# A change to a kernel

A Trainium2 kernel in raw Bass. Each change is traced through the code before it is run; then its result is given, and at the end why.

## The inputs

From the reference program:

~~~python
kernel_name = 'mk_gnn_resnorm_d1_gnn_r8_773865'
_drawn_inputs = setup_inputs
def setup_inputs(seed: int=0):
    np.random.seed(seed)
    _w = jnp.asarray
    def _rec_inputs():
        import jax
        import jax.numpy as jnp
        _gk = jax.random.key(seed)
        x = -0.0003713 + 1 * jax.random.normal(jax.random.fold_in(_gk, 1), (12500, 256), jnp.float32)
        src = jax.random.randint(jax.random.fold_in(_gk, 2), (200000,), 0, 12500, jnp.int32)
        dst = jax.random.randint(jax.random.fold_in(_gk, 3), (200000,), 0, 12500, jnp.int32)
        _o = jnp.argsort(dst, stable=True)
        src = src[_o]
        dst = dst[_o]
        edge_weight = jax.random.uniform(jax.random.fold_in(_gk, 12), (200000,), jnp.float32, 0.0, 0.999998)
        return (x, src, dst, edge_weight)
    x, src, dst, edge_weight = _rec_inputs()
    def _L0_gnn_setup():
        import jax, jax.numpy as jnp
        import numpy as np
        N_NODES = 6250
        N_EDGES = 100000
        IN_DIM, HID_DIM, OUT_DIM, N_HEADS = (256, 256, 64, 4)
        ATT_DIM = OUT_DIM * 2 + 1
        key = jax.random.key(seed)
        ks = jax.random.split(key, 8)
        s = 0.05
        return {'x': jax.random.normal(ks[0], (N_NODES, IN_DIM), dtype=jnp.float32), 'idx': jax.random.randint(ks[1], (2, N_EDGES), 0, N_NODES, dtype=jnp.int32), 'elem': jax.random.uniform(ks[2], (N_EDGES,), dtype=jnp.float32), 'W1': jax.random.normal(ks[3], (N_HEADS, IN_DIM, HID_DIM), dtype=jnp.float32) * s, 'b1': jnp.zeros((N_HEADS, HID_DIM), jnp.float32), 'W2': jax.random.normal(ks[4], (N_HEADS, HID_DIM, OUT_DIM), dtype=jnp.float32) * s, 'b2': jnp.zeros((N_HEADS, OUT_DIM), jnp.float32), 'A1': jax.random.normal(ks[5], (N_HEADS, ATT_DIM, ATT_DIM), dtype=jnp.float32) * s, 'ab1': jnp.zeros((N_HEADS, ATT_DIM), jnp.float32), 'A2': jax.random.normal(ks[6], (N_HEADS, ATT_DIM, 1), dtype=jnp.float32) * s, 'ab2': jnp.zeros((N_HEADS, 1), jnp.float32)}
    _L0_gnn_all = _L0_gnn_setup()
    _L0_gnn_in = {k: v for k, v in _L0_gnn_all.items() if k in ('W1', 'b1', 'W2', 'b2', 'A1', 'ab1', 'A2', 'ab2')}
    del _L0_gnn_all
    return {'x': x, 'src': src, 'dst': dst, 'edge_weight': edge_weight, 'L0_gnn_W1': _L0_gnn_in['W1'], 'L0_gnn_b1': _L0_gnn_in['b1'], 'L0_gnn_W2': _L0_gnn_in['W2'], 'L0_gnn_b2': _L0_gnn_in['b2'], 'L0_gnn_A1': _L0_gnn_in['A1'], 'L0_gnn_ab1': _L0_gnn_in['ab1'], 'L0_gnn_A2': _L0_gnn_in['A2'], 'L0_gnn_ab2': _L0_gnn_in['ab2']}
def setup_inputs(seed=0):
    import zlib
    import numpy as np
    out = dict(_drawn_inputs(seed))
    spreads = {'L0_gnn_b1': (0.0, 0.1),
     'L0_gnn_b2': (0.0, 0.1),
     'L0_gnn_ab1': (0.0, 0.8),
     'L0_gnn_ab2': (0.0, 2.0)}
    factors = {'edge_weight': 8.0, 'L0_gnn_A1': 8.0, 'L0_gnn_A2': 8.0}
    for name, (base, spread) in spreads.items():
        noise = np.random.default_rng([zlib.crc32(name.encode()), seed]).standard_normal(out[name].shape)
        drawn = base * np.exp(spread * noise) if base else spread * noise
        out[name] = jnp.asarray(drawn.astype(out[name].dtype))
    for name, factor in factors.items():
        out[name] = (out[name] * factor).astype(out[name].dtype)
    return out
~~~

## The kernel

This version passes the check below. Parts that the changes do not touch are left out, as marked.

~~~python
from contextlib import ExitStack
import concourse.bass as bass
from concourse import mybir
ALU = mybir.AluOpType
ACT = mybir.ActivationFunctionType
F32 = mybir.dt.float32
I32 = mybir.dt.int32
BF16 = mybir.dt.bfloat16
AX_X = mybir.AxisListType.X
def gnn_layer(nc, x, src, dst, weight, W1, b1, W2, b2, A1, ab1, A2, ab2, out):
    N, D = x.shape
    E = src.shape[0]
    H, _, HID = W1.shape
    DO = W2.shape[2]
    AT = 2 * DO + 1
    P = 128
    WN = 125
    W = N // WN
    GROUPS = W // 4
    EP = 125
    EC = E // EP
    CPI = EC // GROUPS
    SUBS = 4
    LOT = CPI // SUBS
    CH = 4
    CHUNKS = LOT // CH
    assert N == WN * W and E == EP * EC and CPI * GROUPS == EC and CHUNKS * CH * SUBS == CPI
    ZW = H * AT
    HF = DO + 1
    QW = ZW + H * HF
    HALF = 2 * AT
    SB = 4
    RING = 16
    SPB = RING // SB
    NT = (E + W * (P - 1)) // P
    NT = -(-NT // RING) * RING
    NSB = NT // SB
    BODIES = NT // RING
    KC = D // P
    MC = H * HID // P
    NG = 4 * WN
    HI, LO = 16, 8
    HCOL = P // HI
    HB = 32
    assert HI <= W <= HI * LO and EC % (2 * HB) == 0
    EPS = 1e-5
    LOW = -1e30
    qf_table = nc.dram_tensor("qf_table", (N, QW), F32, kind="Internal").ap()
    p_table = nc.dram_tensor("p_table", (N, 3 * ZW), BF16, kind="Internal").ap()
    records = nc.dram_tensor("records", (P * NT, 4), F32, kind="Internal").ap()
    shift_rows = nc.dram_tensor("shift_rows", (NSB, H), F32, kind="Internal").ap()
    ctx = ExitStack()
    with ctx:
        def sb(name, shape, dt=F32):
            return ctx.enter_context(nc.sbuf_tensor(name, shape, dt))
        def sem(name):
            return ctx.enter_context(nc.semaphore(name))
# ... lines 58 to 64 left out
        before = sb("before", [P, P], BF16)
# ... lines 66 to 78 left out
        shift = sb("shift", [P, SPB, H])
# ... lines 80 to 85 left out
        win_pack = sb("win_pack", [1, NSB], I32)
        psum = ctx.enter_context(nc.psum_tensor("psum", [P, 8, 512], F32))
# ... lines 88 to 91 left out
        def carve(n):
            used[0] += n
            return acc[:, used[0] - n:used[0]]
# ... lines 95 to 125 left out
        def carve_z(n):
            used_z[0] += n
            return z[:, used_z[0] - n:used_z[0]]
# ... lines 129 to 151 left out
        z_t = z[:, :].rearrange("p (t n) -> p t n", t=RING)
# ... lines 153 to 171 left out
        s_passed = sem("s_passed")
# ... lines 173 to 200 left out
        s_start = sem("s_start")
        s_win = [sem(f"s_win{n}") for n in range(2)]
        s_win_ready = sem("s_win_ready")
        s_rec = sem("s_rec")
        s_onehot = sem("s_onehot")
        s_oht_mm = sem("s_oht_mm")
        s_oht = sem("s_oht")
        s_z_mm = sem("s_z_mm")
        s_z_ev = sem("s_z_ev")
        s_z_zero = sem("s_z_zero")
        s_gather = [sem(f"s_gather{n}") for n in range(RING)]
        s_dot = sem("s_dot")
        s_e_bias = sem("s_e_bias")
        s_e_leaky = sem("s_e_leaky")
        s_bias_mask = sem("s_bias_mask")
        s_head_max = sem("s_head_max")
        s_drop = sem("s_drop")
        s_decay = sem("s_decay")
        s_decayed = sem("s_decayed")
        s_shift_all = sem("s_shift_all")
        s_tmax = sem("s_tmax")
        s_tmax_t = sem("s_tmax_t")
        s_diag = sem("s_diag")
        s_max_b = sem("s_max_b")
        s_shift = sem("s_shift")
        s_esh = sem("s_esh")
        s_w = sem("s_w")
        s_wf = sem("s_wf")
        s_wf_last = sem("s_wf_last")
        s_agg = sem("s_agg")
        s_acc = sem("s_acc")
        s_c_x = [sem(f"s_c_x{n}") for n in range(2)]
        s_c_shifts = sem("s_c_shifts")
        s_c_const = sem("s_c_const")
        s_c_last = sem("s_c_last")
        s_c_diff = sem("s_c_diff")
        s_c_exp = sem("s_c_exp")
        s_c_onehot = sem("s_c_onehot")
# ... lines 239 to 250 left out
        CG = 5
        CGROUPS = W // CG
        CR = 4
        SC = next(NSB // n for n in range(1, NSB) if NSB % n == 0 and NSB // n <= P)
        KS = NSB // SC
        assert CGROUPS * CG == W and CGROUPS % CR == 0
        used_c = [0, 0]
        def carve_c(n, arena):
            used_c[arena] += n
            return (z, rec_all)[arena][:, used_c[arena] - n:used_c[arena]]
# ... lines 261 to 281 left out
        N_W = 16 * (KC + MC + 2 * H + 5 + 2)
        N_EDGE = 13
        N_PARTS = 7
        N_TAB_STEPS = 15
        N_EMPTY = -(-NT * 4 // (SB * 4 * 16))
        N_TAB = -(-NT // 512)
        def live(i, k, off):
            return not isinstance(i, int) or 0 <= i * SPB + k + off < NSB
        def since(eng, semaphore, count):
            if not (isinstance(count, int) and count <= 0):
                eng.wait_ge(semaphore, count)
        def loop(eng, n, body):
            body(0)
            with eng.Fori(1, n) as g:
                body(g)
        def group_at(g):
            return slice(g, g + 1) if isinstance(g, int) else bass.ds(g, 1)
        def live_c(i, k, off):
            return not isinstance(i, int) or 0 <= i * CR + k + off < CGROUPS
        def finish_pipeline(eng, step):
            for k in range(CR):
                step(0, k)
            with eng.Fori(1, CGROUPS // CR) as i:
                for k in range(CR):
                    step(i, k)
            step(CGROUPS // CR, 0)
            step(CGROUPS // CR, 1)
        def win_at(pack, j):
            return nc.s_assert_within((pack // (1 << 7 * j)) % 128 if j else pack % 128, 0, W - 1,
                                      skip_runtime_bounds_check_because="the table is clipped at W - 1")
        def pipeline(eng, step):
            step(-1, 2)
            step(-1, 3)
            for k in range(SPB):
                step(0, k)
            with eng.Fori(1, BODIES - 1) as i:
                for k in range(SPB):
                    step(i, k)
            for k in range(SPB):
                step(BODIES - 1, k)
            step(BODIES, 0)
            step(BODIES, 1)
        @block.sync
        def _(sp):
            sp.dma_start(src_i[0:EP, :], src.rearrange("(p c) -> p c", p=EP)).then_inc(s_edges, 16)
            sp.dma_start(weight_f[0:EP, :], weight.rearrange("(p c) -> p c", p=EP)).then_inc(s_edges, 16)
            sp.dma_start(dst_i[0:EP, :], dst.rearrange("(p c) -> p c", p=EP)).then_inc(s_edges, 16)
            for k in range(KC):
                sp.dma_start(w1_s[:, k, :, :], W1[:, k * P:(k + 1) * P, :].rearrange("h p n -> p h n")).then_inc(s_weights, 16)
            sp.wait_ge(s_const, 2)
            for m in range(MC):
                h, c = m // (HID // P), m % (HID // P)
                sp.dma_start(w2_s[:, m, (h % 2) * DO:(h % 2 + 1) * DO], W2[h, c * P:(c + 1) * P, :]).then_inc(s_weights, 16)
            for h in range(H):
                for u in range(2):
                    sp.dma_start(ad_s[(h % 2) * DO:(h % 2 + 1) * DO, h // 2, u, (h % 2) * AT:(h % 2 + 1) * AT],
                                 A1[h, u * DO:(u + 1) * DO, :]).then_inc(s_weights, 16)
            sp.dma_start(ab1_b, ab1.rearrange("(a h) n -> a (h n)", a=1).to_broadcast([P, ZW])).then_inc(s_weights, 16)
            sp.dma_start(a2_b[:, :], A2.rearrange("(a h) n b -> a (h n b)", a=1).to_broadcast([P, ZW])).then_inc(s_weights, 16)
            sp.dma_start(ab2_b[:, :], ab2.rearrange("(a h) n -> a (h n)", a=1).to_broadcast([P, H])).then_inc(s_weights, 16)
            sp.dma_start(a_row[0:1, :], A1[:, 2 * DO, :].rearrange("(a h) n -> a h n", a=1)).then_inc(s_weights, 16)
            sp.dma_start(b1_s, b1.rearrange("h (c p) -> p (h c)", p=P), allow_slow_non_contiguous=True).then_inc(s_weights, 16)
            for q in range(2):
# ... lines 345 to 347 left out
            EW = SB * 4 * 16
# ... lines 349 to 355 left out
            def load_x(g):
                since(sp, s_xt_mm, g)
                sp.dma_start(x_rows[0:WN, :, :], x_g[group_at(g), :, :, :].rearrange("a p w n -> (a p) w n")).then_inc(s_x, 16)
            def store(g):
                for w in range(4):
                    sp.wait_ge(s_p_lo, g * 4 + w + 1)
                    sp.dma_start(p_g[group_at(g), w, :, :].rearrange("a p n -> (a p) n"), p_out[0:WN, w % 2, :]).then_inc(s_p_st[w % 2], 16)
                    sp.wait_ge(s_q_ev, g * 4 + w + 1)
                    sp.wait_ge(s_t_ev, g * 4 + w + 1)
                    sp.dma_start(qf_g[group_at(g), w, :, :].rearrange("a p n -> (a p) n"), qf_out[0:WN, w % 2, :]).then_inc(s_qf_st[w % 2], 16)
            def group(g):
                load_x(g + 1)
                store(g)
# ... lines 369 to 375 left out
            for slot in range(2):
                for r in range(3):
                    sp.dma_start(p_win[WN + r:WN + r + 1, slot, :], a_parts[0:1, :]).then_inc(s_a_rows, 16)
            sp.wait_ge(s_a_rows, 16 * 6)
            sp.wait_ge(s_tab_step, N_TAB_STEPS)
# ... lines 381 to 388 left out
            with sp.Fori(0, W // 2) as g:
                for v in range(2):
                    done = sp.value_load(end_prev[0:1, bass.ds(g * 2 + v, 1)], min_val=1, max_val=NT + 1)
                    sp.wait_ge(s_z_mm, done)
                    sp.dma_start(p_win[0:WN, v, :], p_w[bass.ds(g, 1), v, :, :].rearrange("a p n -> (a p) n")).then_inc(s_win[v], 16)
                    sp.wait_ge(s_win[v], g * 16 + 16)
                    sp.sem_inc(s_win_ready, 1)
            x_c = x.rearrange("(g w p) n -> g p w n", w=CG, p=WN)
            sp.wait_ge(s_acc, NT)
            sp.wait_ge(s_shift_all, NSB)
            sp.dma_start(shift_rows.rearrange("(a s) h -> a (s h)", a=1), shift_flat[0:1, :]).then_inc(s_c_shifts, 16)
            sp.wait_ge(s_c_shifts, 16)
            sp.dma_start(c_shift[0:SC, :, :], shift_rows.rearrange("(k s) h -> s k h", s=SC),
                         allow_slow_non_contiguous=True).then_inc(s_c_shifts, 16)
            def load(i, k):
                if live_c(i, k, 0):
                    g = i * CR + k
                    since(sp, s_c_add, g - 1)
                    sp.dma_start(c_x[0:WN, k % 2, :, :], x_c[group_at(g), :, :, :].rearrange("a p w n -> (a p) w n")).then_inc(s_c_x[k % 2], 16)
# ... lines 408 to 411 left out
        def _(pool):
# ... lines 413 to 443 left out
            R = rec_src[0:EP, :].rearrange("p (c n) -> p c n", n=4)
            RB = rec_src[0:EP, :].bitcast(BF16).rearrange("p (c n) -> p c n", n=8)
# ... lines 446 to 461 left out
            def scatter(g):
                for s in range(SUBS):
                    pool.wait_ge(s_at, g * 2 * SUBS + 2 * s + 2)
                    pool.sem_inc(s_passed, 1)
                    for c in range(LOT):
                        pool.indirect_dma_start(
                            out=records, out_offset=bass.IndirectOffsetOnAxis(ap=pos_at[0:EP, s, c:c + 1], axis=0),
                            in_=rec_out[0:EP, s, 4 * c:4 * c + 4], in_offset=None, compute_op=ALU.bypass).then_inc(s_scat[s], 16)
            loop(pool, GROUPS, scatter)
            pool.wait_ge(s_start, 1)
            rec_b = rec[:, :, :].bitcast(BF16)
            def step(i, k):
                def tile(off, j):
                    return i * RING + (k + off) * SB + j
                def take_records():
                    o = (k + 2) % SPB * SB
                    if isinstance(i, int) and (i, k) == (0, 2):
                        pool.wait_ge(s_rec_all, 16)
                    if live(i, k, -2):
                        pool.wait_ge(s_tmax, i * SPB + k - 1)
                    pool.tensor_copy(rec[:, o:o + SB, :], rec_words[:, bass.ds(tile(2, 0), SB), :]).then_inc(s_rec, 1)
                    pool.wait_ge(s_rec, i * SPB + k + 3)
                    pool.tensor_tensor(bias_mask[:, o:o + SB, :], ab2_b[:, :].unsqueeze(1).to_broadcast([P, SB, H]),
                                       rec_b[:, o:o + SB, 5:6].to_broadcast([P, SB, H]), ALU.add).then_inc(s_bias_mask, 1)
                def keep_shift():
                    pool.wait_ge(s_shift, i * SPB + (k - 1))
                    pool.sem_inc(s_passed, 1)
                    pool.tensor_copy(shift_all[:, bass.ds(i * SPB + (k - 2), 1), :].rearrange("p a h -> p (a h)"),
                                     shift[:, (k - 2) % SPB, :]).then_inc(s_shift_all, 1)
                def gather(j):
                    slot = ((k + 1) * SB + j) % RING
                    if j == 0:
                        pool.wait_ge(s_rec, i * SPB + k + 2)
                    if live(i, k, -3):
                        pool.wait_ge(s_agg, tile(-3, j) + 1)
                    pool.sem_inc(s_passed, 1)
                    pool.memset(z_t[:, slot, ZW:QW], 0.0).then_inc(s_z_zero, 1)
                    pool.wait_ge(s_z_zero, tile(1, j) + 1)
                    pool.wait_ge(s_z_ev, tile(1, j) + 1)
                    pool.sem_inc(s_passed, 1)
                    pool.indirect_dma_start(
                        out=z_t[:, slot, :], out_offset=None, in_=qf_table,
                        in_offset=bass.IndirectOffsetOnAxis(ap=rec[:, slot, 3:4].bitcast(I32), axis=0),
                        compute_op=ALU.add).then_inc(s_gather[slot], 16)
                def weight_last():
                    zf = z_t[:, ((k - 1) * SB + SB - 1) % RING, ZW:QW].rearrange("p (h f) -> p h f", f=HF)
                    pool.wait_ge(s_w, i * SPB + k)
                    pool.sem_inc(s_passed, 1)
                    pool.tensor_tensor(zf[:, :, 0:DO], zf[:, :, 0:DO], zf[:, :, DO:HF].to_broadcast([P, H, DO]), ALU.mult)\
                        .then_inc(s_wf_last, 1)
                if live(i, k, 2):
                    take_records()
                if live(i, k, 1):
                    gather(0)
                if live(i, k, -2):
                    keep_shift()
                if live(i, k, 1):
                    gather(1)
                if live(i, k, -1):
                    weight_last()
                if live(i, k, 1):
                    gather(2)
                if live(i, k, 1):
                    gather(3)
            pipeline(pool, step)
            pool.wait_ge(s_acc, NT)
            pool.wait_ge(s_shift_all, NSB)
            pool.memset(c_eps, EPS).then_inc(s_c_const, 1)
            pool.iota(c_id, [[SC, KS]], base=0, channel_multiplier=1, allow_small_or_imprecise_dtypes=True).then_inc(s_c_const, 1)
            def add_x(i, k):
                if live_c(i, k, 0):
                    g = i * CR + k
                    pool.wait_ge(s_c_y, g + 1)
                    pool.wait_ge(s_c_x[k % 2], i * (8 * CR) + (k // 2 + 1) * 16)
                    pool.sem_inc(s_passed, 1)
                    pool.tensor_tensor(c_y[0:WN, k, :, :], c_y[0:WN, k, :, :], c_x[0:WN, k % 2, :, :], ALU.add).then_inc(s_c_add, 1)
            finish_pipeline(pool, add_x)
        @block.tensor
        def _(pe):
# ... lines 541 to 543 left out
            def count_windows(g):
                for b in range(2):
                    pe.wait_ge(s_hist_oh, g * 2 + b + 1)
                    for c in range(0, HB, HCOL):
                        mm = pe.matmul(psum[:, 0, 0:HCOL * LO], hi_oh[0:EP, b, c:c + HCOL, :].rearrange("p c n -> p (c n)"),
                                       lo_oh[0:EP, b, c:c + HCOL, :].rearrange("p c n -> p (c n)"),
                                       start=False, stop=False, skip_group_check=True)
                    mm.then_inc(s_hist, 1)
# ... lines 552 to 557 left out
            def prefix(g, q):
                n = g * (CPI // CH) + q
                pe.wait_ge(s_oh, n + 1)
                since(pe, s_carry, n)
                o = psum[:, q % 2, :]
                for c in range(CH):
                    oh = win_oh[0:EP, q % 2, c, :]
                    pe.matmul(o[:, (c + 1) * W:(CH + 1) * W].rearrange("p (c w) -> p c w", w=W), ones_b[0:EP, :],
                              oh.unsqueeze(1).to_broadcast([EP, CH - c, W]), start=(c == 0), stop=False, skip_group_check=True)
                    mm = pe.matmul(o[:, c * W:(c + 1) * W], before[0:EP, :], oh, start=False, stop=(c == CH - 1),
                                   skip_group_check=True)
                mm.then_inc(s_count, 1)
            def hidden(g, m):
                since(pe, s_h_ev, g * MC + max(m - 1, 0))
                if m == 0:
                    pe.wait_ge(s_xt, g * KC + KC)
                    since(pe, s_q_ev, g * 4)
                h, c = m // (HID // P), m % (HID // P)
                for k in range(KC):
                    mm = pe.matmul(psum[:, 2 + m % 2, 0:NG], w1_s[:, k, h, c * P:(c + 1) * P], x_t[:, k, :],
                                   start=(k == 0), stop=(k == KC - 1))
                mm.then_inc(s_h_mm, 1)
            def feats(g, q):
                if q:
                    pe.wait_ge(s_f_ev, g * 2 + 1)
                for m in range(MC // 2 * q, MC // 2 * (q + 1)):
                    pe.wait_ge(s_h_ev, g * MC + m + 1)
                    mm = pe.matmul(psum[:, 4, 0:NG], w2_s[:, m, :], h_t[:, m, :], start=(m == MC // 2 * q),
                                   stop=(m == MC // 2 * (q + 1) - 1))
                mm.then_inc(s_f_mm, 1)
# ... lines 588 to 633 left out
            pe.sem_inc(s_z_mm, 1)
            def z_parts(t, slot, w):
                pe.wait_ge(s_win_ready, w + 1)
                for half in range(2):
                    for part in range(3):
                        mm = pe.matmul(psum[:, slot % 2 * 2 + half, 0:HALF], onehot_t[:, slot % (RING // 2), :],
                                       p_flat[:, bass.ds((w % 2) * (3 * ZW) + (part * ZW + half * HALF), HALF)],
                                       start=(part == 0), stop=(part == 2))
                mm.then_inc(s_z_mm, 1)
            def step(i, k):
                def tile(off, j):
                    return i * RING + (k + off) * SB + j
                def sum_up(off, j):
                    t, slot = tile(off, j), ((k + off) * SB + j) % RING
                    if j == SB - 1:
                        pe.wait_ge(s_wf_last, i * SPB + (k + off) + 1)
                    else:
                        pe.wait_ge(s_wf, (i * SPB + (k + off)) * (SB - 1) + (j + 1))
                    since(pe, s_acc, t - 1)
                    pe.matmul(psum[:, 4 + slot % 2, 0:H * HF], onehot[:, slot, :], z_t[:, slot, ZW:QW], start=True, stop=True)\
                      .then_inc(s_agg, 1)
                def hidden_src(j):
                    slot = ((k + 1) * SB + j) % RING
                    w = win_at(pack, j)
                    if j == 0:
                        pe.wait_ge(s_oht, i * SPB + k + 2)
                    since(pe, s_z_ev, tile(1, j) - 1)
                    z_parts(tile(1, j), slot, w)
                def turn():
                    pe.wait_ge(s_onehot, i * SPB + k + 3)
                    if live(i, k, 1):
                        pe.wait_ge(s_oht, i * SPB + k + 2)
                    for j in range(SB):
                        mm = pe.transpose(psum[:, 6, j * P:(j + 1) * P], onehot[:, ((k + 2) * SB + j) % RING, :], ident[:, :])
                    mm.then_inc(s_oht_mm, 1)
                def max_t():
                    pe.wait_ge(s_tmax, i * SPB + k)
                    pe.transpose(psum[0:H, 7, 0:P], tile_max[:, (k - 1) % SPB, :], ident[:, :]).then_inc(s_tmax_t, 1)
                def max_to_all():
                    pe.wait_ge(s_diag, i * SPB + k)
                    pe.matmul(psum[:, 7, P:P + H], ones_f[0:H, :], max_diag[:, (k - 1) % SPB, :], start=True, stop=True)\
                      .then_inc(s_max_b, 1)
                if live(i, k, 1):
                    pack = pe.value_load(win_pack[0:1, bass.ds(i * SPB + (k + 1), 1)], min_val=0, max_val=(1 << 28) - 1)
                if live(i, k, -2):
                    sum_up(-2, 1)
                if live(i, k, 1):
                    hidden_src(0)
                if live(i, k, -1):
                    max_t()
                if live(i, k, -2):
                    sum_up(-2, 2)
                if live(i, k, 1):
                    hidden_src(1)
                if live(i, k, -1):
                    max_to_all()
                if live(i, k, -2):
                    sum_up(-2, 3)
                if live(i, k, 1):
                    hidden_src(2)
                if live(i, k, -1):
                    sum_up(-1, 0)
                if live(i, k, 2):
                    turn()
                if live(i, k, 1):
                    hidden_src(3)
            pipeline(pe, step)
            pe.wait_ge(s_c_pick, KS)
            for k in range(KS):
                mm = pe.matmul(psum[:, 0, 0:W * H], ones_f[0:SC, :], c_pick[0:SC, k, :, :].rearrange("p w h -> p (w h)"),
                               start=(k == 0), stop=(k == KS - 1))
            mm.then_inc(s_c_factor, 1)
        @block.scalar
        def _(act):
            act.wait_ge(s_weights, N_W)
            def group(g):
                act.wait_ge(s_xt_mm, g + 1)
                since(act, s_h_mm, g * MC)
                for c in range(KC):
                    act.activation(x_t[:, c, :], psum[:, [7, 4][c], 0:NG], ACT.Copy).then_inc(s_xt, 1)
                since(act, s_f_mm, g * 2)
                for m in range(MC):
# ... lines 716 to 721 left out
                for w in range(4):
                    n = g * 4 + w
                    act.wait_ge(s_p_ev, n + 1)
                    since(act, s_p_st[w % 2], g * 32 + w // 2 * 16)
                    act.activation(p_out[0:WN, w % 2, 0:ZW], p_f[0:WN, :], ACT.Copy).then_inc(s_p_hi, 1)
                    act.wait_ge(s_q_mm, n + 1)
                    since(act, s_qf_st[w % 2], g * 32 + w // 2 * 16)
                    act.activation(qf_out[0:WN, w % 2, 0:ZW].rearrange("p (q n) -> p q n", q=2), psum[0:WN, 2:4, 0:HALF],
                                   ACT.Copy).then_inc(s_q_ev, 1)
                    act.wait_ge(s_p_rest, n + 1)
                    act.activation(p_out[0:WN, w % 2, ZW:2 * ZW], p_f[0:WN, :], ACT.Copy).then_inc(s_p_mid, 1)
            loop(act, GROUPS, group)
            act.wait_ge(s_start, 1)
            def step(i, k):
                def tile(off, j):
                    return i * RING + (k + off) * SB + j
                def weight(off, j):
                    slot = ((k + off) * SB + j) % RING
                    act.wait_ge(s_w, i * SPB + (k + off) + 1)
                    for h in range(H):
                        o = ZW + h * HF
                        op = act.activation(z_t[:, slot, o:o + DO], z_t[:, slot, o:o + DO], ACT.Copy, scale=z_t[:, slot, o + DO:o + HF])
                    op.then_inc(s_wf, 1)
                def take_hidden(j):
                    slot = ((k + 1) * SB + j) % RING
                    act.wait_ge(s_z_mm, tile(1, j) + 2)
                    if live(i, k, -3):
                        act.wait_ge(s_agg, tile(-3, j) + 1)
                    act.activation(z_t[:, slot, 0:ZW].rearrange("p (q n) -> p q n", q=2),
                                   psum[:, slot % 2 * 2:slot % 2 * 2 + 2, 0:HALF], ACT.Copy).then_inc(s_z_ev, 1)
                def exps():
                    o, kk = (k - 1) % SPB * SB, (k - 1) % SPB
                    act.wait_ge(s_esh, i * SPB + k)
                    act.activation(z_t[:, o:o + SB, ZW:QW].rearrange("p t (h f) -> p t h f", f=HF)[:, :, :, DO],
                                   e_sh[:, o:o + SB, :], ACT.Exp).then_inc(s_w, 1)
                    act.wait_ge(s_drop, i * SPB + k)
                    act.activation(decay[:, kk, :], drop[:, kk, :], ACT.Exp).then_inc(s_decay, 1)
                def take_turned():
                    o = k % 2 * SB
                    act.wait_ge(s_oht_mm, i * SPB + k + 3)
                    if live(i, k, 0):
                        act.wait_ge(s_z_mm, tile(0, SB - 1) + 2)
                    act.activation(onehot_t[:, o:o + SB, :].rearrange("p t n -> p (t n)"), psum[:, 6, :], ACT.Copy).then_inc(s_oht, 1)
                if live(i, k, -2):
                    weight(-2, 2)
                if live(i, k, 1):
                    take_hidden(0)
                if live(i, k, 1):
                    take_hidden(1)
                if live(i, k, -1):
                    exps()
                if live(i, k, -1):
                    weight(-1, 0)
                if live(i, k, 1):
                    take_hidden(2)
                if live(i, k, -1):
                    weight(-1, 1)
                if live(i, k, 2):
                    take_turned()
                if live(i, k, 1):
                    take_hidden(3)
            pipeline(act, step)
            act.wait_ge(s_c_diff, 1)
            act.activation(c_exp[0:SC], c_shift[0:SC], ACT.Exp).then_inc(s_c_exp, 1)
            act.wait_ge(s_c_const, 2)
            o_c = out.rearrange("(g w p) n -> g p w n", w=CG, p=WN)
            def scale(i, k):
                g = i * CR + k
                if live_c(i, k, -1):
                    b = (k - 1) % CR
# ... lines 792 to 805 left out
        def _(dve):
            R = rec_src[0:EP, :].rearrange("p (c n) -> p c n", n=4)
# ... lines 808 to 833 left out
            def edge_onehot(g, c, b):
                return dve.tensor_tensor(win_oh[0:EP, b, :, :],
                                         edge_win[0:EP, bass.ds(g * CPI + c, CH)].unsqueeze(2).to_broadcast([EP, CH, W]),
                                         iota_win[0:EP, :, :], ALU.is_equal)
            def count_windows(g):
                for b in range(2):
                    since(dve, s_hist, g * 2 + b)
                    for oh, digit, n in ((hi_oh, edge_hi, HI), (lo_oh, edge_lo, LO)):
                        op = dve.tensor_tensor(oh[0:EP, b, :, :],
                                               digit[0:EP, bass.ds((g * 2 + b) * HB, HB)].unsqueeze(2).to_broadcast([EP, HB, n]),
                                               iota_win[0:EP, 0:1, 0:n].to_broadcast([EP, HB, n]), ALU.is_equal)
                    op.then_inc(s_hist_oh, 1)
            loop(dve, EC // (2 * HB), count_windows)
            dve.wait_ge(s_hist, EC // HB + 1)
            dve.wait_ge(s_masks, 3 + HCOL)
            dve.tensor_tensor(by_col, psum[:, 0, 0:HCOL * LO].rearrange("p (c n) -> p c n", c=HCOL), same_col, ALU.mult).then_inc(s_fold, 1)
            dve.wait_ge(s_fold, 1)
            dve.tensor_reduce(by_lo, by_col.rearrange("p c n -> p n c"), AX_X, ALU.add).then_inc(s_fold, 1)
            dve.wait_ge(s_fold, 2)
            dve.tensor_tensor(by_hi, same_hi, by_lo.unsqueeze(1).to_broadcast([P, HI, LO]), ALU.mult).then_inc(s_fold, 1)
            dve.wait_ge(s_fold_mm, 1)
            dve.tensor_copy(counts[:, :], psum[:, 1, 0:W]).then_inc(s_base, 1)
            dve.wait_ge(s_base, 1)
            dve.tensor_scalar(sizes_i[:, :], counts[:, :], float(P - 1), None, ALU.add).then_inc(s_base, 1)
            dve.wait_ge(s_base, 2)
            dve.tensor_scalar(sizes_i[:, :], sizes_i[:, :], -P, None, ALU.bitwise_and).then_inc(s_base, 1)
            dve.wait_ge(s_base, 3)
            dve.tensor_copy(sizes[:, :], sizes_i[:, :]).then_inc(s_tab_step, 1)
            dve.wait_ge(s_tab_step, 1)
            dve.tensor_tensor_scan(ends[:, :], ones_f[:, 0:W], sizes[:, :], 0.0, ALU.mult, ALU.add).then_inc(s_base, 1)
            dve.wait_ge(s_base, 4)
            dve.tensor_tensor(count_t[:, 1, CH * W:(CH + 1) * W], ends[:, :], sizes[:, :], ALU.subtract).then_inc(s_tab_step, 1)
# ... lines 866 to 868 left out
            def picked(g, s, q):
                n = s * CHUNKS + q
                return g * (SUBS * (CHUNKS + 3)) + (n + 1 + n // CHUNKS * 3)
            def sort_onehot(g, s, q):
                n = g * (CPI // CH) + s * CHUNKS + q
                since(dve, s_count, n)
                since(dve, s_pos, picked(g, s, q - 2))
                edge_onehot(g, s * LOT + q * CH, q % 2).then_inc(s_oh, 1)
            def sort_pick(g, s, q):
# ... lines 878 to 881 left out
                dve.tensor_tensor(count_t[:, q % 2, :].rearrange("p (c w) -> p c w", w=W),
                                  psum[:, q % 2, 0:(CH + 1) * W].rearrange("p (c w) -> p c w", w=W),
                                  count_t[:, (q + 1) % 2, CH * W:].unsqueeze(1).to_broadcast([P, CH + 1, W]), ALU.add).then_inc(s_carry, 1)
                dve.wait_ge(s_carry, n + 2)
                for c in range(CH):
# ... lines 887 to 891 left out
            def sort_places(g, s):
# ... lines 893 to 901 left out
                dve.scalar_tensor_tensor(out=pos_at[0:EP, s, :], in0=pos_p[0:EP, :], scalar=float(NT), in1=pos_t[0:EP, :],
                                         op0=ALU.mult, op1=ALU.add).then_inc(s_at, 1)
                dve.tensor_copy(rec_out[0:EP, s, :].bitcast(I32),
                                rec_src[0:EP, bass.ds((g * CPI + s * LOT) * 4, LOT * 4)].bitcast(I32)).then_inc(s_at, 1)
            pf = p_f[0:WN, :]
            def p_sum(g, w):
                n, b = g * 4 + w, w % 2
                dve.wait_ge(s_p_mm, n + 1)
                since(dve, s_p_lo, n)
                dve.tensor_tensor(pf.rearrange("p (q n) -> p q n", q=2), psum[0:WN, 5:7, 0:HALF],
                                  ab1_b[0:WN, :].rearrange("p (q n) -> p q n", q=2), ALU.add).then_inc(s_p_ev, 1)
                dve.wait_ge(s_t_mm, n + 1)
                since(dve, s_qf_st[b], g * 32 + w // 2 * 16)
                dve.tensor_copy(qf_out[0:WN, b, ZW:QW].rearrange("p (h f) -> p h f", f=HF)[:, :, 0:DO],
                                psum[0:WN, 7, 0:H * DO].rearrange("p (h f) -> p h f", h=H)).then_inc(s_t_ev, 1)
            def p_rest(g, w):
                n, b = g * 4 + w, w % 2
                dve.wait_ge(s_p_hi, n + 1)
                dve.tensor_tensor(pf, pf, p_out[0:WN, b, 0:ZW], ALU.subtract).then_inc(s_p_rest, 1)
            def p_last(g, w):
                n, b = g * 4 + w, w % 2
                dve.wait_ge(s_p_mid, n + 1)
                dve.wait_ge(s_p_rest, n + 1)
                dve.tensor_tensor(p_out[0:WN, b, 2 * ZW:3 * ZW], pf, p_out[0:WN, b, ZW:2 * ZW], ALU.subtract).then_inc(s_p_lo, 1)
            beside = {10: [(p_sum, 0)], 11: [(p_rest, 0)], 12: [(p_last, 0), (p_sum, 1)], 13: [(p_rest, 1)],
                      14: [(p_last, 1), (p_sum, 2)], 15: [(p_rest, 2), (p_last, 2), (p_sum, 3), (p_rest, 3), (p_last, 3)]}
            def group(g):
                for n in range(SUBS * CHUNKS + 1):
                    if n < SUBS * CHUNKS:
                        sort_onehot(g, n // CHUNKS, n % CHUNKS)
                    if n:
                        sort_pick(g, (n - 1) // CHUNKS, (n - 1) % CHUNKS)
                        if n % CHUNKS == 0:
                            sort_places(g, (n - 1) // CHUNKS)
                        for work, w in beside.get(n - 1, []):
                            work(g, w)
# ... lines 938 to 988 left out
            def step(i, k):
                def tile(off, j):
                    return i * RING + (k + off) * SB + j
                def sbn(off):
                    return i * SPB + (k + off)
                if live(i, k, -2):
# ... lines 995 to 997 left out
                def bias():
                    dve.wait_ge(s_dot, tile(-1, SB - 1) + 1)
                    dve.wait_ge(s_bias_mask, sbn(0))
                    dve.tensor_tensor(ev, er, bias_mask[:, o:o + SB, :], ALU.add).then_inc(s_e_bias, 1)
                def leaky():
                    dve.wait_ge(s_e_bias, sbn(0))
                    dve.scalar_tensor_tensor(out=ev, in0=ev, scalar=0.2, in1=ev, op0=ALU.mult, op1=ALU.max).then_inc(s_e_leaky, 1)
                def tiles_max():
                    dve.wait_ge(s_e_leaky, sbn(0))
                    dve.tensor_reduce(tile_max[:, kk, :], ev.rearrange("p t h -> p h t"), AX_X, ALU.max).then_inc(s_tmax, 1)
                def heads_max():
                    dve.wait_ge(s_tmax_t, sbn(0))
                    dve.tensor_reduce(head_max[:, kk:kk + 1], psum[0:H, 7, 0:P], AX_X, ALU.max).then_inc(s_head_max, 1)
                def diagonal():
                    dve.wait_ge(s_head_max, sbn(0))
                    dve.tensor_scalar(max_diag[:, kk, :], ident[0:H, 0:H], head_max[:, kk:kk + 1], None, ALU.mult).then_inc(s_diag, 1)
                def new_shift():
                    dve.wait_ge(s_max_b, sbn(0))
                    since(dve, s_shift, sbn(-1))
                    dve.tensor_tensor(shift[:, kk, :], psum[:, 7, P:P + H], shift[:, kp, :], ALU.max).then_inc(s_shift, 1)
                def shifted():
                    dve.wait_ge(s_shift, sbn(0))
                    dve.tensor_tensor(e_sh[:, o:o + SB, :], ev,
                                      shift[:, kk, :].unsqueeze(1).to_broadcast([P, SB, H]), ALU.subtract).then_inc(s_esh, 1)
                    dve.tensor_tensor(drop[:, kk, :], shift[:, kp, :], shift[:, kk, :], ALU.subtract).then_inc(s_drop, 1)
                def add_sums(j):
                    t = tile(-2, j)
                    a = acc[0:WN, bass.ds(win_at(pack, j) * (H * HF), H * HF)]
                    dve.wait_ge(s_decayed, sbn(-1)) if j == 0 else dve.wait_ge(s_acc, t)
                    dve.wait_ge(s_agg, t + 1)
                    dve.tensor_tensor(a, a, psum[0:WN, 4 + j % 2, 0:H * HF], ALU.add).then_inc(s_acc, 1)
                def decay_sums():
                    a = acc[0:WN, bass.ds(win_at(pack, 0) * (H * HF), H * HF)].rearrange("p (h f) -> p h f", h=H)
                    dve.wait_ge(s_decay, sbn(-1))
                    since(dve, s_acc, tile(-2, 0))
                    dve.tensor_tensor(a, a, decay[0:WN, (k - 2) % SPB, :].unsqueeze(2).to_broadcast([WN, H, HF]), ALU.mult)\
                       .then_inc(s_decayed, 1)
                def onehots():
                    oo = (k + 2) % SPB * SB
                    dve.wait_ge(s_rec, sbn(2) + 1)
                    if live(i, k, -2):
                        dve.wait_ge(s_agg, tile(-2, SB - 1) + 1)
                    dve.tensor_tensor(onehot[:, oo:oo + SB, 0:WN], iota_row[:, :].unsqueeze(1).to_broadcast([P, SB, WN]),
                                      rec[:, oo:oo + SB, 0:1].to_broadcast([P, SB, WN]), ALU.is_equal)
                    dve.tensor_copy(onehot[:, oo:oo + SB, WN:P], rec_b[:, oo:oo + SB, 2:5]).then_inc(s_onehot, 1)
                after = [[[(-1, bias)], [(-1, leaky)], [(-1, tiles_max), (-2, decay_sums)], [(-2, add_sums, 0)]],
                         [[(-1, heads_max)], [(-1, diagonal)], [(-2, add_sums, 1)], [(-1, new_shift)]],
                         [[(-1, shifted)], [(-2, add_sums, 2)], [(2, onehots)], []],
                         [[], [(-2, add_sums, 3)], [], []]]
                for j in range(SB):
                    for h in range(H):
                        if live(i, k, 0):
                            slot = k * SB + j
                            if h == 0:
                                dve.wait_ge(s_gather[slot], i * 16 + 16)
                            own = z_t[:, slot, h * AT:(h + 1) * AT]
                            op = dve.scalar_tensor_tensor(out=own, in0=own, scalar=0.0,
                                                          in1=a2_b[:, h * AT:(h + 1) * AT], op0=ALU.max, op1=ALU.mult,
                                                          accum_out=e_raw[:, slot, h:h + 1])
                            if h == H - 1:
                                op.then_inc(s_dot, 1)
                        for off, work, *args in after[j][h]:
                            if live(i, k, off):
                                work(*args)
            pipeline(dve, step)
            dve.wait_ge(s_acc, NT)
            dve.wait_ge(s_shift_all, NSB)
            dve.tensor_copy(c_last[:, :], last_sb[:, :]).then_inc(s_c_last, 1)
            dve.wait_ge(s_c_shifts, 32)
# ... lines 1067 to 1074 left out
            for k in range(KS):
                dve.tensor_tensor(c_pick[0:SC, k, :, :], c_oh[0:SC, k, :].unsqueeze(2).to_broadcast([SC, W, H]),
                                  c_exp[0:SC, k, :].unsqueeze(1).to_broadcast([SC, W, H]), ALU.mult).then_inc(s_c_pick, 1)
            dve.wait_ge(s_c_factor, 1)
            dve.tensor_copy(c_s[0:WN], psum[0:WN, 0, 0:W * H].rearrange("p (w h) -> p w h", w=W)).then_inc(s_c_coef, 1)
            dve.wait_ge(s_c_coef, 1)
            dve.tensor_tensor(c_d[0:WN], acc_w[0:WN].rearrange("p w (h f) -> p w h f", f=HF)[:, :, :, DO], c_s[0:WN], ALU.mult).then_inc(s_c_coef, 1)
            dve.wait_ge(s_c_coef, 2)
            dve.tensor_scalar(c_d[0:WN], c_d[0:WN], 1e-10, None, ALU.add).then_inc(s_c_coef, 1)
            dve.wait_ge(s_c_coef, 3)
            dve.reciprocal(c_k[0:WN], c_d[0:WN]).then_inc(s_c_coef, 1)
            dve.wait_ge(s_c_coef, 4)
            dve.tensor_tensor(c_k[0:WN], c_k[0:WN], c_s[0:WN], ALU.mult).then_inc(s_c_coef, 1)
            dve.wait_ge(s_c_coef, 5)
            def finish(i, k):
# ... lines 1090 to 1113 left out
                if live_c(i, k, -2):
                    b = (k - 2) % CR
                    dve.wait_ge(s_c_inv, g - 1)
                    dve.scalar_tensor_tensor(out=c_nb[0:WN, b, :], in0=c_mv[0:WN, b, :, 0], scalar=-1.0, in1=c_is[0:WN, b, :],
                                             op0=ALU.mult, op1=ALU.mult).then_inc(s_c_bias, 1)
            finish_pipeline(dve, finish)
_INS = ["x", "src", "dst", "edge_weight", "L0_gnn_W1", "L0_gnn_b1", "L0_gnn_W2", "L0_gnn_b2",
        "L0_gnn_A1", "L0_gnn_ab1", "L0_gnn_A2", "L0_gnn_ab2"]
def kernel(**inputs):
# ... lines 1123 to 1128 left out
    for name in _INS:
        a = _np.ascontiguousarray(inputs[name])
        arrays[f"in_{name}_dram"] = a
        args.append(nc.dram_tensor(f"in_{name}_dram", a.shape, _mybir.dt.from_np(a.dtype), kind="ExternalInput").ap())
    args.append(nc.dram_tensor("out_0_dram", arrays["in_x_dram"].shape, _mybir.dt.float32, kind="ExternalOutput").ap())
# ... lines 1134 to 1137 left out
~~~

## The check

Each version is built for the chip and then run in the instruction-level simulator with its race detector on. The run must end, and the outputs must be finite and agree with the reference within bounds. A version can fail by a data race, a semaphore race, a deadlock, NaN or inf, wrong values, a read of memory that it has not written, or a refusal by the build. The simulator fills memory that was never written with NaN and refuses most reads of bytes that still belong to an earlier tile.

## Change 1, to the kernel above

~~~diff
--- before.py
+++ after.py
@@ -207,7 +207,6 @@
         s_oht = sem("s_oht")
         s_z_mm = sem("s_z_mm")
         s_z_ev = sem("s_z_ev")
-        s_z_zero = sem("s_z_zero")
         s_gather = [sem(f"s_gather{n}") for n in range(RING)]
         s_dot = sem("s_dot")
         s_e_bias = sem("s_e_bias")
@@ -226,7 +225,6 @@
         s_esh = sem("s_esh")
         s_w = sem("s_w")
         s_wf = sem("s_wf")
-        s_wf_last = sem("s_wf_last")
         s_agg = sem("s_agg")
         s_acc = sem("s_acc")
         s_c_x = [sem(f"s_c_x{n}") for n in range(2)]
@@ -495,20 +493,10 @@
                     if live(i, k, -3):
                         pool.wait_ge(s_agg, tile(-3, j) + 1)
                     pool.sem_inc(s_passed, 1)
-                    pool.memset(z_t[:, slot, ZW:QW], 0.0).then_inc(s_z_zero, 1)
-                    pool.wait_ge(s_z_zero, tile(1, j) + 1)
-                    pool.wait_ge(s_z_ev, tile(1, j) + 1)
-                    pool.sem_inc(s_passed, 1)
                     pool.indirect_dma_start(
                         out=z_t[:, slot, :], out_offset=None, in_=qf_table,
                         in_offset=bass.IndirectOffsetOnAxis(ap=rec[:, slot, 3:4].bitcast(I32), axis=0),
-                        compute_op=ALU.add).then_inc(s_gather[slot], 16)
-                def weight_last():
-                    zf = z_t[:, ((k - 1) * SB + SB - 1) % RING, ZW:QW].rearrange("p (h f) -> p h f", f=HF)
-                    pool.wait_ge(s_w, i * SPB + k)
-                    pool.sem_inc(s_passed, 1)
-                    pool.tensor_tensor(zf[:, :, 0:DO], zf[:, :, 0:DO], zf[:, :, DO:HF].to_broadcast([P, H, DO]), ALU.mult)\
-                        .then_inc(s_wf_last, 1)
+                        compute_op=ALU.bypass).then_inc(s_gather[slot], 16)
                 if live(i, k, 2):
                     take_records()
                 if live(i, k, 1):
@@ -517,8 +505,6 @@
                     keep_shift()
                 if live(i, k, 1):
                     gather(1)
-                if live(i, k, -1):
-                    weight_last()
                 if live(i, k, 1):
                     gather(2)
                 if live(i, k, 1):
@@ -645,20 +631,17 @@
                     return i * RING + (k + off) * SB + j
                 def sum_up(off, j):
                     t, slot = tile(off, j), ((k + off) * SB + j) % RING
-                    if j == SB - 1:
-                        pe.wait_ge(s_wf_last, i * SPB + (k + off) + 1)
-                    else:
-                        pe.wait_ge(s_wf, (i * SPB + (k + off)) * (SB - 1) + (j + 1))
+                    pe.wait_ge(s_wf, t + 1)
                     since(pe, s_acc, t - 1)
                     pe.matmul(psum[:, 4 + slot % 2, 0:H * HF], onehot[:, slot, :], z_t[:, slot, ZW:QW], start=True, stop=True)\
                       .then_inc(s_agg, 1)
                 def hidden_src(j):
-                    slot = ((k + 1) * SB + j) % RING
+                    slot = (k * SB + j) % RING
                     w = win_at(pack, j)
                     if j == 0:
-                        pe.wait_ge(s_oht, i * SPB + k + 2)
-                    since(pe, s_z_ev, tile(1, j) - 1)
-                    z_parts(tile(1, j), slot, w)
+                        pe.wait_ge(s_oht, i * SPB + k + 1)
+                    since(pe, s_z_ev, tile(0, j) - 1)
+                    z_parts(tile(0, j), slot, w)
                 def turn():
                     pe.wait_ge(s_onehot, i * SPB + k + 3)
                     if live(i, k, 1):
@@ -673,30 +656,29 @@
                     pe.wait_ge(s_diag, i * SPB + k)
                     pe.matmul(psum[:, 7, P:P + H], ones_f[0:H, :], max_diag[:, (k - 1) % SPB, :], start=True, stop=True)\
                       .then_inc(s_max_b, 1)
-                if live(i, k, 1):
-                    pack = pe.value_load(win_pack[0:1, bass.ds(i * SPB + (k + 1), 1)], min_val=0, max_val=(1 << 28) - 1)
+                if live(i, k, 0):
+                    pack = pe.value_load(win_pack[0:1, bass.ds(i * SPB + k, 1)], min_val=0, max_val=(1 << 28) - 1)
+                    hidden_src(0)
                 if live(i, k, -2):
                     sum_up(-2, 1)
-                if live(i, k, 1):
-                    hidden_src(0)
+                if live(i, k, 0):
+                    hidden_src(1)
+                if live(i, k, -2):
+                    sum_up(-2, 2)
                 if live(i, k, -1):
                     max_t()
+                if live(i, k, 0):
+                    hidden_src(2)
                 if live(i, k, -2):
-                    sum_up(-2, 2)
-                if live(i, k, 1):
-                    hidden_src(1)
+                    sum_up(-2, 3)
                 if live(i, k, -1):
                     max_to_all()
-                if live(i, k, -2):
-                    sum_up(-2, 3)
-                if live(i, k, 1):
-                    hidden_src(2)
+                if live(i, k, 0):
+                    hidden_src(3)
+                if live(i, k, 2):
+                    turn()
                 if live(i, k, -1):
                     sum_up(-1, 0)
-                if live(i, k, 2):
-                    turn()
-                if live(i, k, 1):
-                    hidden_src(3)
             pipeline(pe, step)
             pe.wait_ge(s_c_pick, KS)
             for k in range(KS):
@@ -742,13 +724,6 @@
                         o = ZW + h * HF
                         op = act.activation(z_t[:, slot, o:o + DO], z_t[:, slot, o:o + DO], ACT.Copy, scale=z_t[:, slot, o + DO:o + HF])
                     op.then_inc(s_wf, 1)
-                def take_hidden(j):
-                    slot = ((k + 1) * SB + j) % RING
-                    act.wait_ge(s_z_mm, tile(1, j) + 2)
-                    if live(i, k, -3):
-                        act.wait_ge(s_agg, tile(-3, j) + 1)
-                    act.activation(z_t[:, slot, 0:ZW].rearrange("p (q n) -> p q n", q=2),
-                                   psum[:, slot % 2 * 2:slot % 2 * 2 + 2, 0:HALF], ACT.Copy).then_inc(s_z_ev, 1)
                 def exps():
                     o, kk = (k - 1) % SPB * SB, (k - 1) % SPB
                     act.wait_ge(s_esh, i * SPB + k)
@@ -764,22 +739,13 @@
                     act.activation(onehot_t[:, o:o + SB, :].rearrange("p t n -> p (t n)"), psum[:, 6, :], ACT.Copy).then_inc(s_oht, 1)
                 if live(i, k, -2):
                     weight(-2, 2)
-                if live(i, k, 1):
-                    take_hidden(0)
-                if live(i, k, 1):
-                    take_hidden(1)
+                    weight(-2, 3)
+                if live(i, k, 2):
+                    take_turned()
                 if live(i, k, -1):
                     exps()
-                if live(i, k, -1):
                     weight(-1, 0)
-                if live(i, k, 1):
-                    take_hidden(2)
-                if live(i, k, -1):
                     weight(-1, 1)
-                if live(i, k, 2):
-                    take_turned()
-                if live(i, k, 1):
-                    take_hidden(3)
             pipeline(act, step)
             act.wait_ge(s_c_diff, 1)
             act.activation(c_exp[0:SC], c_shift[0:SC], ACT.Exp).then_inc(s_c_exp, 1)
@@ -1040,16 +1006,26 @@
                     dve.tensor_tensor(onehot[:, oo:oo + SB, 0:WN], iota_row[:, :].unsqueeze(1).to_broadcast([P, SB, WN]),
                                       rec[:, oo:oo + SB, 0:1].to_broadcast([P, SB, WN]), ALU.is_equal)
                     dve.tensor_copy(onehot[:, oo:oo + SB, WN:P], rec_b[:, oo:oo + SB, 2:5]).then_inc(s_onehot, 1)
+                def add_src(off, j):
+                    slot = ((k + off) * SB + j) % RING
+                    dve.wait_ge(s_gather[slot], (i + (k + off) // SPB) * 16 + 16)
+                    dve.wait_ge(s_z_mm, tile(off, j) + 2)
+                    own = z_t[:, slot, 0:ZW].rearrange("p (q n) -> p q n", q=2)
+                    dve.tensor_tensor(own, psum[:, slot % 2 * 2:slot % 2 * 2 + 2, 0:HALF], own, ALU.add).then_inc(s_z_ev, 1)
                 after = [[[(-1, bias)], [(-1, leaky)], [(-1, tiles_max), (-2, decay_sums)], [(-2, add_sums, 0)]],
                          [[(-1, heads_max)], [(-1, diagonal)], [(-2, add_sums, 1)], [(-1, new_shift)]],
                          [[(-1, shifted)], [(-2, add_sums, 2)], [(2, onehots)], []],
                          [[], [(-2, add_sums, 3)], [], []]]
                 for j in range(SB):
+                    if j < SB - 1 and live(i, k, 0):
+                        add_src(0, j + 1)
+                    elif j == SB - 1 and live(i, k, 1):
+                        add_src(1, 0)
                     for h in range(H):
                         if live(i, k, 0):
                             slot = k * SB + j
                             if h == 0:
-                                dve.wait_ge(s_gather[slot], i * 16 + 16)
+                                dve.wait_ge(s_z_ev, tile(0, j) + 1)
                             own = z_t[:, slot, h * AT:(h + 1) * AT]
                             op = dve.scalar_tensor_tensor(out=own, in0=own, scalar=0.0,
                                                           in1=a2_b[:, h * AT:(h + 1) * AT], op0=ALU.max, op1=ALU.mult,
~~~

### Trace

1. The hunks in order.
- `s_z_zero` and `s_wf_last` are dropped.
- Pool `gather`: the memset of `z_t[:, slot, ZW:QW]` and the waits on `s_z_zero` and `s_z_ev` go, and `ALU.add` becomes `ALU.bypass`. `weight_last` and its call go.
- PE `sum_up`: one wait, `s_wf >= t + 1`.
- PE `hidden_src`: works on `tile(0, j)` with `s_oht >= i*SPB+k+1`. The step order and the `pack` load move to block k. PSUM banks 0-3.
- ACT: `take_hidden` goes, `weight(-2, 3)` is added, `take_turned` moves ahead of `exps`.
- DVE: `add_src` adds PSUM banks 0-3 into `z_t[:, slot, 0:ZW]` and increments `s_z_ev`. The dot waits on `s_z_ev`.

2. Names. The printed users of both deleted semaphores are gone with them. `pe` loads `pack` under `live(i, k, 0)`, and every `hidden_src` stands under the same condition, so it is bound.

3. Value of z. Before: ACT wrote the PSUM product to 0:516, Pool zeroed 516:776, and the DMA added the table row. Now the DMA writes the row over 0:776 and DVE adds the product to 0:516. The results are the same sums. The DO column of each head comes from the table row as before and is overwritten by `exps` before `weight` reads it. No zero fill is needed with bypass.

4. Legality of `add_src`. One input is PSUM, one is SBUF, and the output is SBUF fp32. The Trainium skill (PSUM) allows VectorE at most one tensor input from PSUM; this has one. Shapes: [128, 2, 258] on all three sides, 2*258 = 516 = ZW. The output equals an input element for element.

5. Does the gather overwrite a slot still in use? At step k it writes block k+1 into the slots of block k-3 after `s_agg >= tile(-3, j) + 1`. That matmul waited `s_wf`, ACT's weights waited `s_w`, `exps` waited `s_esh`, and DVE reached `shifted` after `bias` waited `s_dot`. Dots, scaling and aggregation of the old tile are all behind it. The first four blocks use fresh slots after `pool.wait_ge(s_start, 1)`. What increments `s_start` is left out; the row read from `qf_table` already needs the stores finished there.

6. Who orders the table row before DVE's add? `dve.wait_ge(s_gather[slot], (i + (k + off) // SPB) * 16 + 16)`. At i=-1, k=3, off=1: slot 0, (-1+1)*16+16 = 16, the first gather. At i=2, k=3, off=1: slot 0, 64, the fourth use (tile 48). At i=2, k=1, off=0, tile 2: slot 6, 48, the third use. The next DMA on a slot follows `s_agg` of the prior one, hence after DVE's wait: no two DMAs fill one count. The semaphore reaches the full 16 each time, as the skill's DMA page requires.

7. Product before add. PE's initial increment makes tile t's completion t+2; `add_src` waits `tile(off, j) + 2`. Bank reuse: tile t writes banks of t-2 after `s_z_ev >= t-1`, the count once t-2 has been added. For tile 2 that is 1, tile 0's add; tile 3 waits 2. While DVE reads banks 0-1, PE can only be in 2-3. No collision.

8. Dot after add. `dve.wait_ge(s_z_ev, tile(0, j) + 1)`: the add of tile j is that increment, and the add of j+1 touches another slot. The gather wait was removed from the dot, but the add passed it.

9. `onehot_t` has 8 slots. `take_turned` at step k writes block k+2 at `k % 2 * SB`, over block k, whose products now run in the same step. It waits `s_z_mm >= tile(0, 3) + 2`, exactly the last `hidden_src` of step k. Block k+1 occupies the other half. `hidden_src(0)` waits `s_oht >= k+1`, block k turned. Closed in both directions.

10. Does `s_wf` count tiles in order? ACT at step k: (k-2,2), (k-2,3), (k-1,0), (k-1,1). Step 0 gives none; step 1 gives tiles 0, 1; step 2 gives 2, 3, 4, 5. So t+1 is exact. PE order is (k-2,1), (k-2,2), (k-2,3), (k-1,0), also by tile.

11. Deadlock, start. DVE step (-1,3), j=2, makes the second `onehots`; at j=3 `add_src(1, 0)` waits `s_z_mm >= 2`. PE step (-1,3) has only `turn`, needing `s_onehot >= 2` (given) and `s_oht >= 1` (ACT step (-1,2)). PE step (0,0) `hidden_src(0)` needs `s_oht >= 1` and no `s_z_ev`. It runs and DVE goes on.

12. Deadlock, middle step k, by DVE position.
- j=0: `add_src(0, 1)` needs `hidden_src(1)`, behind `sum_up(-2, 1)`, whose weight came in ACT step k-1. `add_sums(-2, 0)` needs PE step k-1.
- j=1: `add_src(0, 2)` needs `sum_up(-2, 2)` (ACT's first op of step k; `s_acc >= tile(-2, 1)` from j=0) and `max_t` (`s_tmax` from j=0). `new_shift` needs `max_to_all`, behind `sum_up(-2, 3)`: `s_acc >= tile(-2, 2)` comes from h=2, before h=3.
- j=2: `add_src(0, 3)` needs `hidden_src(3)`, `s_z_ev >= tile(0, 2)`, given at j=0. Then `shifted`, `add_sums(-2, 2)`, `onehots`.
- j=3: `add_src(1, 0)` needs PE step k+1, so all of PE step k: `turn` (`onehots` from j=2), `sum_up(-1, 0)` with `s_wf` from ACT after `take_turned` (needs `turn`, which stands before `sum_up(-1, 0)`) and `exps` (`s_esh` from j=2); `s_acc >= tile(-2, 3)` from j=2. The next `hidden_src(0)` needs `s_z_ev >= tile(0, 3)`, given at j=2.
Each edge points back, and `turn` ahead of `sum_up(-1, 0)` is what keeps it open.

13. Pool. `take_records` waits DVE's tmax of block k-2 (step k-1, j=0), and `keep_shift` its shift (j=1). Neither needs gathers of block k+1. Gather (k+1, 3) waits `s_agg` of (k-3, 3), PE step k-1. `s_w` is no longer needed.

14. Did a removed Pool wait order something else? `keep_shift` reads `shift[(k-2) % SPB]`; `new_shift` three steps later rewrites it. The memset wait used to show Pool's copy finished. Still present: the next step's `take_records` copy follows it on Pool's queue and increments `s_rec`, which `onehots` awaits in DVE step k+1, before the rewrite in k+3. Its reads and those of the copy are on the same partitions, so each core does them in its own order. `rec` indices: rewritten after tmax of block k-2, whose dots came after the gather waits in `add_src`. Closed.

15. Windows. SP waits `s_z_mm >= done`, PE still runs tiles in order with the same counts, and `z_parts` waits `s_win_ready >= w + 1`. Later products only delay loads.

16. Last trips. At (BODIES-1, 3), `live(i, k, 1)` is NSB < NSB, false, so no extra add. (BODIES, 0) gives weights (-2,2), (-2,3), (-1,0), (-1,1); (BODIES, 1) gives the last two, total NT. PE's final matmul to bank 0 waits `s_c_pick`, after all DVE adds. The `z` arena is reused after `s_acc >= NT`, which implies every gather and scaling. Lines of `finish` and `scale` left out are untouched.

17. Weighing. No fault was found. The riskiest access is `add_src(1, 0)`, which reaches a step ahead in both wait count and PE order; it is closed by the `(i + (k + off) // SPB) * 16 + 16` wait and by PE's `hidden_src(0)` standing first in its step. The unseen `s_start` increment leaves a small doubt. The forecast is that the version passes.

Verdict before the run: it passes the check (chance of passing: 88 in 100).

### Result

The version failed with a data race.

~~~text
RaceCondition: Single-core race (core 0)
WRITE(shift) without proper synchronization with prior op READ(shift) which is Pool instruction #4538, but this WRITE is only synchronized with Pool instructions through #4536.
Prior Instruction I-1233 :  PL TensorCopy out=[dt.float32@shift_all_set+1644:[[1664, 128], [1, 4]]] in=[dt.float32@shift_set+12:[[16, 128], [1, 4]]]  update:S[s_shift_all]++1
Current Instruction I-7831 : DVE TensorTensor wait:S[s_shift]>=415 out=[dt.float32@shift_set+12:[[16, 128], [1, 4]]] in=[dt.float32@psum_set+3712:[[4096, 128], [1, 4]], dt.float32@shift_set+8:[[16, 128], [1, 4]]] op=AluOpType.max  update:S[s_shift]++1
~~~

## Trying a fix

The message sets Pool's `keep_shift` read against DVE's `new_shift` write. Offset 1644 in `shift_all` is 411 * 4, so the read is of block 411, slot 3, in step 413. The wait 415 puts the write in step 416, block 415, also slot 3. Step 14 relied on the next `take_records`, but that call needs `live(i, k, 2)`: its last trip is step 413, before that step's `keep_shift`. `bias` and `onehots` therefore prove nothing later. The change removed the memset whose `s_z_zero` and wait stood behind the copy; a gather's DMA completion does not report it. The repair has to supply an order from each copy to the rewrite four blocks on. `s_shift_all` already counts the copies; in `new_shift`, `sbn(-4)` counts blocks through the overwritten one (412 here). No other Pool read of `shift` is printed.

~~~diff
--- before.py
+++ after.py
@@ -981,4 +981,5 @@
                     dve.wait_ge(s_max_b, sbn(0))
                     since(dve, s_shift, sbn(-1))
+                    since(dve, s_shift_all, sbn(-4))
                     dve.tensor_tensor(shift[:, kk, :], psum[:, 7, P:P + H], shift[:, kp, :], ALU.max).then_inc(s_shift, 1)
                 def shifted():
~~~

For block 415 the wait is `s_shift_all >= 412`, reached by the copy of block 411, and every earlier rewrite is covered alike. Block 3 waits for 0, which passes at once. Pool makes the needed copy three steps earlier, after a shift already produced, so no cycle arises. The increments follow Pool's order, and later ones come after those counted. A hidden fault in the finish remains the main risk, but the reported write is in the last live block. Chance of passing: 90 in 100.

The patched version passed the check.

The run confirms that the missing order lay between Pool's copy and DVE's rewrite of `shift`, and shows no second fault; the patched version was not run on a chip. The patch cures the fault with the exact count. Only block 415's write lacked an order, so for earlier blocks the wait repeats one they have. A wait on the `BODIES` trip alone would do by the code, untested. Every part of the change stays.

## Why change 1 failed

The rule that decides the case is the message's own: a write must be synchronized with the prior read. In the passing kernel the memset after the copy was awaited through `s_z_zero` before Pool issued the gather that DVE awaits. `weight_last` gave a second path through `s_wf_last`. For a chip, the Trainium skill (GPSIMD) says that completion gates only what waits on the semaphore. Whether the copy could lag that far was not run and is unclear.

The trace in hindsight. Step 14 went wrong. It named the right pair, then closed it with "the next step's `take_records` copy follows it on Pool's queue and increments `s_rec`". That was assumed for every step, though the call stands under `if live(i, k, 2):`. The write of block b comes in step b+1, and the saving `take_records` would be in step b-1, for block b+1. Only for b = NSB - 1 does that block not exist, so exactly one trip is unprotected.

Step 16 ran the last trips for DVE's `live(i, k, 1)`, ACT's weights and PE's final matmul, but not for Pool's `live(i, k, 2)`. It therefore never retested the path on which step 14 relied, and step 17 ranked `add_src` as the riskiest access. Step 12 has a small slip that changes nothing: the `s_z_ev >= tile(0, 3)` of the next `hidden_src(0)` is reached by `add_src(0, 2)` at j=1, not at j=2. Step 14 was right that the memset wait had shown the copy finished. That removed wait needed a replacement on every trip, the tail included, and the patched version supplies one.

To carry over. When a removed wait also ordered a ring buffer's reader before its next writer, test the substitute path on the last blocks too, against the `live` condition of each instruction in it. For the race detector, a later DMA's completion does not show that an earlier Pool compute instruction finished, unless Pool had waited, directly or through another engine that had waited, for it or for a compute instruction behind it, or had drained, before it issued the DMA.
